# A change to a kernel

A Trainium2 kernel in Tile for eight cores. Each change is traced through the code before it is run; then its result is given, and at the end why.

## The inputs

From the reference program:

~~~python
kernel_name = 'mk_prb_d1_jaxref_r8_dca872'
_drawn_inputs = setup_float32
def setup_float32(seed: int=0):
    np.random.seed(seed)
    _w = jnp.asarray
    def _L0_attn_setup():
        import jax, jax.numpy as jnp
        import numpy as np
        EMB = 128
        HEADS = 16
        HEAD_SIZE = EMB // HEADS
        B, T = (2, 256)
        key = jax.random.key(0)
        k1, k2, k3 = jax.random.split(key, 3)
        x = jax.random.normal(k1, (B, T, EMB), dtype=jnp.float32)
        w_qkv = jax.random.normal(k2, (EMB, 3 * EMB), dtype=jnp.float32) * EMB ** (-0.5)
        w_proj = jax.random.normal(k3, (EMB, EMB), dtype=jnp.float32) * EMB ** (-0.5)
        b_proj = jnp.zeros((EMB,), dtype=jnp.float32)
        return {'x': x, 'w_qkv': w_qkv, 'w_proj': w_proj, 'b_proj': b_proj}
    _L0_attn_in = _L0_attn_setup()
    def _L0_ffn_setup():
        import jax, jax.numpy as jnp
        import numpy as np
        HIDDEN = 128
        INTER = 512
        N_EXPERTS = 8
        TOP_K = 2
        INIT_STD = 0.02
        key = jax.random.key(0)
        ks = jax.random.split(key, 6)
        x = jax.random.normal(ks[0], (2, 128, HIDDEN), dtype=jnp.float32)
        Wg = jax.random.normal(ks[1], (N_EXPERTS, HIDDEN), dtype=jnp.float32) * INIT_STD
        W1 = jax.random.normal(ks[2], (N_EXPERTS, HIDDEN, INTER), dtype=jnp.float32) * INIT_STD
        b1 = jnp.zeros((N_EXPERTS, INTER), dtype=jnp.float32)
        W2 = jax.random.normal(ks[3], (N_EXPERTS, INTER, HIDDEN), dtype=jnp.float32) * INIT_STD
        b2 = jnp.zeros((N_EXPERTS, HIDDEN), dtype=jnp.float32)
        return {'x': x, 'Wg': Wg, 'W1': W1, 'b1': b1, 'W2': W2, 'b2': b2}
    _L0_ffn_in = _L0_ffn_setup()
    _d = {'L0_attn_x': _L0_attn_in['x'], 'L0_attn_w_qkv': _L0_attn_in['w_qkv'], 'L0_attn_w_proj': _L0_attn_in['w_proj'], 'L0_attn_b_proj': _L0_attn_in['b_proj'], 'L0_ffn_Wg': _L0_ffn_in['Wg'], 'L0_ffn_W1': _L0_ffn_in['W1'], 'L0_ffn_b1': _L0_ffn_in['b1'], 'L0_ffn_W2': _L0_ffn_in['W2'], 'L0_ffn_b2': _L0_ffn_in['b2']}
    _x0 = _d['L0_attn_x']
    _d['L0_attn_x'] = jax.random.normal(jax.random.fold_in(jax.random.key(0), 1), (4, 1024, 128), dtype=_x0.dtype)
    del _x0
    return _d
def setup_float32(seed=0):
    import zlib
    import numpy as np
    out = dict(_drawn_inputs(seed))
    spreads = {'L0_attn_b_proj': (0.0, 0.1), 'L0_ffn_b1': (0.0, 0.483), 'L0_ffn_b2': (0.0, 0.1)}
    factors = {}
    for name, (base, spread) in spreads.items():
        noise = np.random.default_rng([zlib.crc32(name.encode()), seed]).standard_normal(out[name].shape)
        drawn = base * np.exp(spread * noise) if base else spread * noise
        out[name] = jnp.asarray(drawn.astype(out[name].dtype))
    for name, factor in factors.items():
        out[name] = (out[name] * factor).astype(out[name].dtype)
    return out
def setup_inputs():
    return {k: jnp.asarray(v).astype(jnp.bfloat16) for k, v in setup_float32(0).items()}
~~~

## The kernel

This version passes the check below.

~~~python
import concourse.bass as bass
import concourse.tile as tile
from concourse import mybir
from concourse.masks import make_identity
BF = mybir.dt.bfloat16
F32 = mybir.dt.float32
ACTF = mybir.ActivationFunctionType
ALU = mybir.AluOpType
ET = mybir.EngineType
PSUM = bass.MemoryType.PSUM
SCALE = 8 ** -0.5
def input_shard_spec():
    return {"L0_attn_x": (("core_a", "core_b"), None, None)}
def kernel(tc, ins, outs):
    nc = tc.nc
    x = ins["L0_attn_x"]
    wqkv, wproj, bproj = ins["L0_attn_w_qkv"], ins["L0_attn_w_proj"], ins["L0_attn_b_proj"]
    Wg, W1, b1, W2, b2 = (ins["L0_ffn_" + k] for k in ("Wg", "W1", "b1", "W2", "b2"))
    out = outs[0]
    par_sp = nc.sync.partition_id() % 2
    par_v = nc.vector.partition_id() % 2
    import contextlib
    with contextlib.ExitStack() as st:
        cst = st.enter_context(tc.tile_pool(name="cst", bufs=1))
        wk = st.enter_context(tc.tile_pool(name="wk", bufs=1))
        pp = st.enter_context(tc.tile_pool(name="pp", bufs=4))
        sm = st.enter_context(tc.tile_pool(name="sm", bufs=2))
        psS = st.enter_context(tc.tile_pool(name="psS", bufs=2, space=PSUM))
        psA = st.enter_context(tc.tile_pool(name="psA", bufs=2, space=PSUM))
        xin = cst.tile([128, 8, 128], BF, name="xin")
        xv = x[0].rearrange("(j p) c -> p j c", p=128)
        nc.sync.dma_start(out=xin[:, 0:4, :], in_=xv[:, 0:4, :])
        nc.scalar.dma_start(out=xin[:, 4:8, :], in_=xv[:, 4:8, :])
        wq = cst.tile([128, 384], BF, name="wq")
        nc.sync.dma_start(out=wq[:], in_=wqkv[:, :])
        wg = cst.tile([8, 128], BF, name="wg")
        nc.scalar.dma_start(out=wg[:], in_=Wg[:, :])
        wp = cst.tile([128, 128], BF, name="wp")
        nc.scalar.dma_start(out=wp[:], in_=wproj[:, :])
        b2p = cst.tile([9, 128], BF, name="b2p")
        nc.sync.dma_start(out=b2p[0:8, :], in_=b2[:, :])
        nc.sync.dma_start(out=b2p[8:9, :], in_=bproj[:].unsqueeze(0))
        b1t = cst.tile([128, 8, 4], BF, name="b1t")
        nc.sync.dma_start(out=b1t[:], in_=b1.rearrange("e (p k) -> p e k", k=4), allow_slow_non_contiguous=True)
        xo = cst.tile([128, 4, 128], BF, name="xo")
        xov = x[0].rearrange("(c p two) d -> two p c d", p=128, two=2)
        nc.sync.dma_start(out=xo[:], in_=xov[bass.ds(par_sp, 1), :, :, :].squeeze(0))
        w1 = cst.tile([128, 8, 512], BF, name="w1")
        w2 = cst.tile([128, 8, 4, 128], BF, name="w2")
        for g in range(2):
            nc.sync.dma_start(out=w1[:, 4 * g:4 * g + 4, :], in_=W1[4 * g:4 * g + 4].rearrange("e h i -> h e i"))
            nc.sync.dma_start(out=w2[:, 4 * g:4 * g + 4], in_=W2[4 * g:4 * g + 4].rearrange("e (p k) h -> p e k h", k=4))
        ident = cst.tile([128, 128], BF, name="ident")
        make_identity(nc, ident[:])
        vz = cst.tile([128, 8, 16, 32], BF, name="vz")
        nc.gpsimd.memset(vz[:].bitcast(F32), 0.0)
        oz = cst.tile([128, 4, 4, 8], BF, name="oz")
        nc.gpsimd.memset(oz[:], 0.0)
        for j in range(4):
            nc.gpsimd.memset(oz[:, j, j, :], 1.0)
        km = cst.tile([128, 4], F32, name="km")
        kmi = cst.tile([128, 4, 4], F32, name="kmi")
        nc.gpsimd.memset(kmi[:], 1.0)
        nc.gpsimd.affine_select(out=kmi[:], in_=kmi[:], pattern=[[-8, 4], [-32, 4]], compare_op=ALU.is_ge, fill=0.0, base=0, channel_multiplier=1)
        nc.gpsimd.affine_select(out=kmi[:], in_=kmi[:], pattern=[[8, 4], [32, 4]], compare_op=ALU.is_ge, fill=0.0, base=7, channel_multiplier=-1)
        nc.vector.tensor_reduce(out=km[:], in_=kmi[:], axis=mybir.AxisListType.X, op=ALU.add)
        iot = cst.tile([128, 130], F32, name="iot")
        nc.gpsimd.iota(iot[:], pattern=[[1, 130]], base=0, channel_multiplier=-1, allow_small_or_imprecise_dtypes=True)
        msk = cst.tile([128, 64], BF, name="msk")
        nc.vector.tensor_scalar(out=msk[:], in0=iot[:].rearrange("p (q two) -> p two q", two=2)[:, bass.ds(par_v, 1), 0:64].squeeze(1),
                                scalar1=0.0, scalar2=None, op0=ALU.is_ge)
        ioe = cst.tile([128, 8], F32, name="ioe")
        nc.gpsimd.iota(ioe[:], pattern=[[1, 8]], base=0, channel_multiplier=0, allow_small_or_imprecise_dtypes=True)
        mhalf = cst.tile([128, 8], F32, name="mhalf")
        nc.gpsimd.memset(mhalf[:], -0.5)
        tA = cst.tile([128, 512], F32, name="tA")
        tB = cst.tile([128, 512], F32, name="tB")
        tC = cst.tile([128, 512], BF, name="tC")
        tD = cst.tile([128, 512], BF, name="tD")
        nc.gpsimd.memset(tA[:], 1.4)
        nc.gpsimd.memset(tB[:], 0.5)
        nc.gpsimd.memset(tD[:], 0.5)
        nc.gpsimd.tensor_tensor(out=tC[:], in0=tA[:], in1=tB[:], op=ALU.pow)
        nc.gpsimd.tensor_tensor(out=tC[:], in0=tA[:,0:1].to_broadcast([128,512]), in1=tD[:], op=ALU.pow)
        nc.gpsimd.tensor_tensor(out=tC[:], in0=tC[:], in1=tD[:], op=ALU.mult)
        nc.gpsimd.tensor_tensor(out=tC[:,0:256], in0=tC[:,0:256], in1=tD[:,0:256], op=ALU.mult)
        nc.gpsimd.tensor_scalar(out=tC[:], in0=tD[:], scalar1=tA[:,0:1], scalar2=tA[:,1:2], op0=ALU.is_equal, op1=ALU.mult)
        nc.gpsimd.tensor_scalar(out=tC[:], in0=tD[:], scalar1=tA[:,0:1], scalar2=tA[:,1:2], op0=ALU.add, op1=ALU.mult)
        nc.gpsimd.tensor_copy(out=tC[:], in_=tD[:])
        nc.vector.tensor_tensor(out=tC[:], in0=tC[:], in1=tD[:], op=ALU.mult)
        nc.vector.tensor_scalar(out=tC[:], in0=tD[:], scalar1=tA[:,0:1], scalar2=tA[:,1:2], op0=ALU.is_equal, op1=ALU.mult)
        nc.vector.tensor_scalar(out=tC[:], in0=tD[:], scalar1=tA[:,0:1], scalar2=None, op0=ALU.is_equal)
        nc.vector.tensor_scalar(out=tC[:], in0=tD[:], scalar1=1.0, scalar2=2.0, op0=ALU.is_equal, op1=ALU.mult)
        stt = cst.tile([128, 8, 6], F32, name="stt")
        mv = cst.tile([128, 8, 2], F32, name="mv")
        rs = cst.tile([128, 8], F32, name="rs")
        xn = cst.tile([128, 8, 128], BF, name="xn")
        for j in range(8):
            nc.vector.bn_stats(out=stt[:, j, :], in_=xin[:, j, :])
        for j in range(8):
            nc.vector.bn_aggr(out=mv[:, j, :], in_=stt[:, j, :])
        ve = cst.tile([128, 8], F32, name="ve")
        nc.vector.tensor_scalar(out=ve[:], in0=mv[:, :, 1], scalar1=1e-5, scalar2=None, op0=ALU.add)
        nc.gpsimd.tensor_tensor(out=rs[:], in0=ve[:], in1=mhalf[:], op=ALU.pow)
        for j in range(8):
            nc.vector.tensor_scalar(out=xn[:, j, :], in0=xin[:, j, :], scalar1=mv[:, j, 0:1], scalar2=rs[:, j:j + 1],
                                    op0=ALU.subtract, op1=ALU.mult)
        xnT = cst.tile([128, 1024], BF, name="xnT")
        tp = psA.tile([128, 1024], BF, name="tp", tag="acc")
        for j in range(8):
            nc.tensor.transpose(tp[:, 128 * j:128 * (j + 1)], xn[:, j, :], ident[:])
        nc.vector.tensor_copy(out=xnT[:, 0:512], in_=tp[:, 0:512])
        nc.scalar.copy(out=xnT[:, 512:1024], in_=tp[:, 512:1024])
        xq = cst.tile([128, 512], BF, name="xq")
        nc.vector.tensor_copy(out=xq[:], in_=xnT[:].rearrange("c (n two) -> c two n", two=2)[:, bass.ds(par_v, 1), :].squeeze(1))
        wgT = cst.tile([128, 8], BF, name="wgT")
        tg = psA.tile([128, 8], BF, name="tg", tag="acc")
        nc.tensor.transpose(tg[:], wg[:], ident[0:8, 0:8])
        nc.vector.tensor_copy(out=wgT[:], in_=tg[:])
        qT = cst.tile([128, 512], BF, name="qT")
        kT = cst.tile([128, 1024], BF, name="kT")
        kz = cst.tile([128, 4, 1024], BF, name="kz")
        pk = psS.tile([128, 3, 512], F32, name="pk", tag="S")
        for h in range(2):
            nc.tensor.matmul(pk[:, h, :], lhsT=wq[:, 128:256], rhs=xnT[:, 512 * h:512 * (h + 1)], start=True, stop=True)
        nc.tensor.matmul(pk[:, 2, :], lhsT=wq[:, 0:128], rhs=xq[:], start=True, stop=True)
        nc.vector.tensor_copy(out=kT[:, 0:512], in_=pk[:, 0, :])
        nc.scalar.copy(out=kT[:, 512:1024], in_=pk[:, 1, :])
        nc.scalar.copy(out=qT[:], in_=pk[:, 2, :])
        for j in range(4):
            nc.vector.tensor_scalar(out=kz[:, j, :], in0=kT[:], scalar1=km[:, j:j + 1], scalar2=None, op0=ALU.mult)
        pv = psS.tile([128, 3, 512], F32, name="pv", tag="S")
        for kb in range(8):
            nc.tensor.matmul(pv[:, kb // 4, 128 * (kb % 4):128 * (kb % 4 + 1)], lhsT=xnT[:, 128 * kb:128 * (kb + 1)],
                             rhs=wq[:, 256:384], start=True, stop=True)
        vzv = vz[:].rearrange("p k (i j) w -> p k i j w", j=4)
        for j in range(4):
            for hf in range(2):
                nc.vector.tensor_copy(
                    out=vzv[:, 4 * hf:4 * hf + 4, :, j, 8 * j:8 * j + 8].rearrange("p k i d -> p (k i) d"),
                    in_=pv[:, hf, :].rearrange("p (ki j d) -> p ki j d", j=4, d=8)[:, :, j, :])
        pg = psA.tile([128, 4, 8], F32, name="pg", tag="acc")
        for c in range(4):
            nc.tensor.matmul(pg[:, c, :], lhsT=xq[:, 128 * c:128 * (c + 1)], rhs=wgT[:], start=True, stop=True)
        lg = cst.tile([128, 4, 8], F32, name="lg")
        nc.vector.tensor_copy(out=lg[:], in_=pg[:])
        mx = cst.tile([128, 4, 8], F32, name="mx")
        mi = cst.tile([128, 4, 8], mybir.dt.uint32, name="mi")
        for c in range(4):
            nc.vector.max(out=mx[:, c, :], in_=lg[:, c, :])
            nc.vector.max_index(out=mi[:, c, :], in_max=mx[:, c, :], in_values=lg[:, c, :])
        mif = cst.tile([128, 4, 2], F32, name="mif")
        nc.vector.tensor_copy(out=mif[:], in_=mi[:, :, 0:2])
        dl = cst.tile([128, 4], F32, name="dl")
        nc.vector.tensor_tensor(out=dl[:], in0=mx[:, :, 1], in1=mx[:, :, 0], op=ALU.subtract)
        ed = cst.tile([128, 4], F32, name="ed")
        nc.scalar.activation(out=ed[:], in_=dl[:], func=ACTF.Exp)
        wt = cst.tile([128, 4, 2], F32, name="wt")
        e1 = cst.tile([128, 4], F32, name="e1")
        nc.vector.tensor_scalar(out=e1[:], in0=ed[:], scalar1=1.0, scalar2=None, op0=ALU.add)
        nc.vector.reciprocal(out=wt[:, :, 0], in_=e1[:])
        nc.vector.tensor_tensor(out=wt[:, :, 1], in0=wt[:, :, 0], in1=ed[:], op=ALU.mult)
        gt = cst.tile([128, 4, 9], F32, name="gt")
        nc.gpsimd.memset(gt[:], 1.0)
        oh = cst.tile([128, 4, 8], F32, name="oh")
        for c in range(4):
            nc.vector.tensor_scalar(out=oh[:, c, :], in0=ioe[:], scalar1=mif[:, c, 0:1], scalar2=wt[:, c, 0:1], op0=ALU.is_equal, op1=ALU.mult)
            nc.vector.tensor_scalar(out=gt[:, c, 0:8], in0=ioe[:], scalar1=mif[:, c, 1:2], scalar2=wt[:, c, 1:2], op0=ALU.is_equal, op1=ALU.mult)
        nc.vector.tensor_tensor(out=gt[:, :, 0:8], in0=gt[:, :, 0:8], in1=oh[:], op=ALU.add)
        gb = cst.tile([128, 4, 9], BF, name="gb")
        nc.vector.tensor_copy(out=gb[:], in_=gt[:])
        gT = cst.tile([9, 512], BF, name="gT")
        tgt = psA.tile([9, 512], BF, name="tgt", tag="acc")
        for c in range(4):
            nc.tensor.transpose(tgt[:, 128 * c:128 * (c + 1)], gb[:, c, :], ident[:])
        nc.vector.tensor_copy(out=gT[:], in_=tgt[:])
        b1f = cst.tile([128, 8, 4], F32, name="b1f")
        nc.vector.tensor_copy(out=b1f[:], in_=b1t[:])
        ym = cst.tile([128, 4, 128], F32, name="ym")
        nc.vector.tensor_copy(out=ym[:], in_=xo[:])
        yb = cst.tile([128, 4, 128], BF, name="yb")
        def sets_of(c):
            if c == 0:
                banks = [([(4 * i + 2 * u, 0, 2, 0), (4 * i + 2 * u + 1, 0, 2, 192)], 384) for u in range(2) for i in range(4)]
                groups = [banks]
            elif c == 1:
                groups = [[([(4 * i + j, 0, 4, 0)], 448) for j in range(4) for i in range(4)]]
            elif c == 2:
                groups = [[([(4 * i + j, 0, 4, 0)], 512) for j in range(4) for i in range(4)],
                          [([(4 * i + 2 * u, 4, 6, 0), (4 * i + 2 * u + 1, 4, 6, 192)], 384) for u in range(2) for i in range(4)]]
            else:
                groups = [[([(4 * i + j, 0, 4, 0)], 512) for j in range(4) for i in range(4)],
                          [([(4 * i + j, 4, 8, 0)], 448) for j in range(4) for i in range(4)]]
            res = []
            for g in groups:
                for a in range(0, len(g), 3):
                    res.append(g[a:a + 3])
            return res
        def pieces(c, bank):
            r = []
            for (h, k0, k1, col) in bank[0]:
                for kb in range(k0, k1):
                    n = 64 if kb == 2 * c + 1 else 128
                    r.append((h, kb, col, n))
                    col += n
            return r
        def do_S(c, s):
            ps = psS.tile([128, 3, 512], F32, name="ps", tag="S")
            lists = [pieces(c, b) for b in s]
            for k in range(max(map(len, lists))):
                for b, l in enumerate(lists):
                    if k < len(l):
                        h, kb, col, n = l[k]
                        i, j = h // 4, h % 4
                        nc.tensor.matmul(ps[:, b, col:col + n], lhsT=kz[32 * i:32 * i + 32, j, 128 * kb:128 * kb + 128],
                                         rhs=qT[32 * i:32 * i + 32, 128 * c + 128 - n:128 * c + 128], start=True, stop=True)
            return ps
        def do_exp(c, s, ps):
            w = s[0][1]
            pt = pp.tile([128, 3, 512], BF, name="pt", tag="pt")
            nc.scalar.activation(out=pt[:, 0:len(s), 0:w], in_=ps[:, 0:len(s), 0:w], func=ACTF.Exp, scale=SCALE)
            nb = len(s)
            offs = [col for (h, kb, col, n) in pieces(c, s[0]) if kb >= 2 * c]
            for o in offs:
                v = pt[:, 0:nb, o:o + 64]
                nc.vector.tensor_tensor(out=v, in0=v, in1=msk[:].unsqueeze(1).broadcast_to([128, nb, 64]), op=ALU.mult)
            return pt
        started = {}
        def do_PV(c, s, pt, acc, last):
            lists = [pieces(c, b) for b in s]
            for k in range(max(map(len, lists))):
                for b, l in enumerate(lists):
                    if k < len(l):
                        h, kb, col, n = l[k]
                        i, j = h // 4, h % 4
                        for (o, lw) in ((0, vz[:, kb, h, :]), (128, oz[:, j].rearrange("p a d -> p (a d)"))):
                            first = (c, i) not in started
                            started[(c, i)] = 1
                            nc.tensor.matmul(acc[32 * i:32 * i + 32, o + 128 - n:o + 128], lhsT=lw, rhs=pt[:, b, col:col + n],
                                             start=first, stop=False, skip_group_check=True, tile_position=(0, 32 * i))
        def attn_chunks(chunks, after=None):
            todo = [(c, s) for c in chunks for s in sets_of(c)]
            ps_next = do_S(*todo[0])
            acc = None
            for n, (c, s) in enumerate(todo):
                ps = ps_next
                if n == 0 or todo[n - 1][0] != c:
                    acc = psA.tile([128, 512], F32, name="acc", tag="acc")
                pt = do_exp(c, s, ps)
                if n + 1 < len(todo):
                    ps_next = do_S(*todo[n + 1])
                do_PV(c, s, pt, acc, False)
                if n + 1 == len(todo) or todo[n + 1][0] != c:
                    rec = sm.tile([128, 128], F32, name="rec")
                    on = sm.tile([128, 128], BF, name="on")
                    nc.vector.reciprocal(out=rec[:], in_=acc[:, 128:256])
                    nc.vector.tensor_tensor(out=on[:], in0=acc[:, 0:128], in1=rec[:], op=ALU.mult)
                    pj = psA.tile([128, 128], F32, name="pj", tag="acc")
                    nc.tensor.matmul(pj[:], lhsT=gT[:, 128 * c:128 * c + 128], rhs=b2p[:], start=True, stop=False)
                    nc.tensor.matmul(pj[:], lhsT=on[:], rhs=wp[:], start=False, stop=True)
                    nc.vector.tensor_tensor(out=ym[:, c, :], in0=ym[:, c, :], in1=pj[:], op=ALU.add)
        def moe():
            for e in range(8):
                g = pp.tile([128, 4, 512], BF, name="g", tag="g", bufs=2)
                for hf in range(2):
                    ph = psS.tile([128, 3, 512], F32, name="ph", tag="S")
                    for q in range(2):
                        ic = 2 * hf + q
                        nc.tensor.matmul(ph[:, q, :], lhsT=w1[:, e, :].rearrange("h (p k) -> h k p", k=4)[:, ic, :], rhs=xq[:], start=True, stop=True)
                    for q in range(2):
                        ic = 2 * hf + q
                        nc.scalar.activation(out=g[:, ic, :], in_=ph[:, q, :], func=ACTF.Gelu, bias=b1f[:, e, ic:ic + 1])
                po = psA.tile([128, 4, 128], F32, name="po", tag="acc")
                for c in range(4):
                    for ic in range(4):
                        nc.tensor.matmul(po[:, c, :], lhsT=g[:, ic, 128 * c:128 * c + 128], rhs=w2[:, e, ic, :], start=(ic == 0), stop=(ic == 3))
                for c in range(4):
                    nc.vector.scalar_tensor_tensor(out=ym[:, c, :], in0=po[:, c, :], scalar=gt[:, c, e:e + 1], in1=ym[:, c, :], op0=ALU.mult, op1=ALU.add)
        attn_chunks([0, 1, 2])
        moe()
        attn_chunks([3])
        nc.vector.tensor_copy(out=yb[:], in_=ym[:])
        every = cst.tile([128, 8, 4, 128], BF, name="every")
        with tc.collective(replica_groups=[list(range(8))], shared_outs=[every[:]], sems=1) as cc:
            (recv,) = cc.sems
            inc = cc.remote_dma_broadcast_einops(every[:], yb[:], remote_sem=recv, repeat="R p c f -> S p R c f")
            cc.wait_inc(recv, inc, acquire=[every[:]])
        for b in range(4):
            ov = out[b].rearrange("(c p two) d -> two p c d", p=128, two=2)
            for t in range(2):
                nc.sync.dma_start(out=ov[t], in_=every[:, 2 * b + t])
~~~

## The check

Each version is built for the chip and then run in the instruction-level simulator with its race detector on. The run must end, and the outputs must be finite and agree with the reference within bounds. A version can fail by a data race, a semaphore race, a deadlock, NaN or inf, wrong values, a read of memory that it has not written, or a refusal by the build. The simulator fills memory that was never written with NaN and refuses most reads of bytes that still belong to an earlier tile. Tile gives a tile its slot at its first write; tiles of one tag take their slots in the order in which the code first writes them, while other ready work may be reordered; a deadlock over slots is found when the kernel is built. The race detector takes semaphore waits and drains, with what follows from them, as order. Queue order serves between TensorE's matmuls and transposes, except in the row-tile case below; on another engine it does not order a compute instruction's write after an earlier compute instruction's read, whatever the distance. It also counts as data races, when nothing orders them, two engines on one PSUM bank and 32-partition quadrant, reads included; two matmuls from different row tiles of one tiling mode into one bank and quadrant; and two Pool instructions in which different Q7 cores both read or both write the same 16 partitions, the cores being counted from each operand's start partition. A wait on an engine's compute instruction covers its earlier compute instructions. Most reads of SBUF or PSUM bytes last written under another tensor's name are refused, padding included.

## Change 1, to the kernel above

~~~diff
--- before.py
+++ after.py
@@ -80,14 +80,12 @@
         nc.gpsimd.memset(tA[:], 1.4)
         nc.gpsimd.memset(tB[:], 0.5)
         nc.gpsimd.memset(tD[:], 0.5)
-        nc.gpsimd.tensor_tensor(out=tC[:], in0=tA[:], in1=tB[:], op=ALU.pow)
-        nc.gpsimd.tensor_tensor(out=tC[:], in0=tA[:,0:1].to_broadcast([128,512]), in1=tD[:], op=ALU.pow)
-        nc.gpsimd.tensor_tensor(out=tC[:], in0=tC[:], in1=tD[:], op=ALU.mult)
-        nc.gpsimd.tensor_tensor(out=tC[:,0:256], in0=tC[:,0:256], in1=tD[:,0:256], op=ALU.mult)
+        nc.gpsimd.tensor_tensor(out=tC[:], in0=tD[:], in1=tD[:], op=ALU.mult)
+        nc.gpsimd.tensor_tensor(out=tC[:,0:256], in0=tD[:,0:256], in1=tD[:,0:256], op=ALU.mult)
         nc.gpsimd.tensor_scalar(out=tC[:], in0=tD[:], scalar1=tA[:,0:1], scalar2=tA[:,1:2], op0=ALU.is_equal, op1=ALU.mult)
         nc.gpsimd.tensor_scalar(out=tC[:], in0=tD[:], scalar1=tA[:,0:1], scalar2=tA[:,1:2], op0=ALU.add, op1=ALU.mult)
         nc.gpsimd.tensor_copy(out=tC[:], in_=tD[:])
-        nc.vector.tensor_tensor(out=tC[:], in0=tC[:], in1=tD[:], op=ALU.mult)
+        nc.vector.tensor_tensor(out=tC[:], in0=tD[:], in1=tD[:], op=ALU.mult)
         nc.vector.tensor_scalar(out=tC[:], in0=tD[:], scalar1=tA[:,0:1], scalar2=tA[:,1:2], op0=ALU.is_equal, op1=ALU.mult)
         nc.vector.tensor_scalar(out=tC[:], in0=tD[:], scalar1=tA[:,0:1], scalar2=None, op0=ALU.is_equal)
         nc.vector.tensor_scalar(out=tC[:], in0=tD[:], scalar1=1.0, scalar2=2.0, op0=ALU.is_equal, op1=ALU.mult)
@@ -101,7 +99,7 @@
             nc.vector.bn_aggr(out=mv[:, j, :], in_=stt[:, j, :])
         ve = cst.tile([128, 8], F32, name="ve")
         nc.vector.tensor_scalar(out=ve[:], in0=mv[:, :, 1], scalar1=1e-5, scalar2=None, op0=ALU.add)
-        nc.gpsimd.tensor_tensor(out=rs[:], in0=ve[:], in1=mhalf[:], op=ALU.pow)
+        nc.scalar.activation(out=rs[:], in_=ve[:], func=ACTF.Ln); nc.scalar.activation(out=rs[:], in_=rs[:], func=ACTF.Exp, scale=-0.5)
         for j in range(8):
             nc.vector.tensor_scalar(out=xn[:, j, :], in0=xin[:, j, :], scalar1=mv[:, j, 0:1], scalar2=rs[:, j:j + 1],
                                     op0=ALU.subtract, op1=ALU.mult)
~~~

### Trace

1. The diff in order.
 - Hunk 1a: two Pool `pow` calls go, one reading `tA` and `tB`, one a broadcast of `tA` and `tD`, both writing `tC`.
 - Hunk 1b: the two Pool `mult` calls that read `tC` and `tD` now read `tD` twice; outputs stay `tC[:]` and `tC[:,0:256]`.
 - Hunk 1c: the first DVE `mult` into `tC` reads `tD` twice.
 - Hunk 2: `rs = pow(ve, mhalf)` on Pool becomes two ScalarE instructions, `Ln` from `ve` into `rs`, then `Exp` with `scale=-0.5` from `rs` into `rs`. No PSUM, pool tag or explicit semaphore is touched.

2. Hunk 1a: does a later line need what the removed lines wrote? The first new write is `out=tC[:], in0=tD[:], in1=tD[:]`, covering all 512 columns. The removed `pow` results were overwritten in `tC` before use outside this block, and no line after the block reads `tC`. `tB` keeps its `memset(tB[:], 0.5)` and loses its only reader. It is a `bufs=1` tile of its own tag, so no later tile waits for its slot. A written tile without a reader already occurs: the final `tC` is one.

3. Hunk 1b: who writes the operands? `nc.gpsimd.memset(tD[:], 0.5)` fills [128, 512] under the name `tD` before the first multiply. `tC` is no longer read here, so no unwritten byte is involved. Values are 0.25 throughout, finite. Both inputs are bf16 in SBUF starting at partition 0, legal for Pool.

4. Do consecutive Pool writes to `tC` clash between Q7 cores? Every operand starts at partition 0, so core k handles partitions 16k to 16k+15 in the memset, both multiplies, both `tensor_scalar` calls and the copy. No two different cores share 16 partitions. The write-after-write edges on `tC` are tracked by the framework from tile accesses.

5. Hunk 1c: the DVE multiply writes `tC` after Pool's `tensor_copy(out=tC[:], in_=tD[:])`. Formerly it also read `tC`; does losing that read lose the order? The output still overlaps `tC`, so a write-after-write edge to Pool remains, and `tD` is a read of Pool's memset. Both DVE inputs start in quadrant 0, so the hang condition over differing quadrants is not met. The remaining readers of `tA[:,0:1]` and `tA[:,1:2]` still follow `memset(tA[:], 1.4)`.

6. Hunk 2, producers: `ve` is [128, 8] F32, written entirely by DVE from `mv[:, :, 1]`, all eight j being filled by `bn_aggr`. `Ln` writes all of `rs`; `Exp` reads those same 8 columns. First consumer j=0 reads `rs[:, 0:1]`, middle j=4 `rs[:, 4:5]`, last j=7 `rs[:, 7:8]`: all written.

7. Does `Exp` see the finished `Ln`, on one engine, in place? ScalarE is strict FIFO, which is not completion. The access history carries a read-after-write edge on `rs`, for which a wait is emitted; DVE then has an edge to the later writer, `Exp`. Inside `Exp`, input and output coincide element for element, so no overlap shift arises.

8. Values: the Trainium skill (ScalarE: Activation LUTs) states `out = func(scale * in + bias)`, so the result is exp(-0.5·ln ve), ve to the power -0.5. Inputs are standard normal rows of 128, so variance is near 1 and `ve` is at least 1e-5: Ln is finite. The same skill bounds exp at about 187 ULP over [-10,10], some 2e-5 relative, far below the bf16 rounding of `xn`.

9. Is a table set a problem? The skill says a back-end pass loads the set before each activation that needs it, and a set with both exp and ln exists. Default bias is the form already used by `ed`. FP32 SBUF operands are legal for ScalarE.

10. Can a cycle form? The chain is DVE `ve`, ACT `Ln`, ACT `Exp`, DVE `xn`, PE transposes, then ACT `copy` of `tp`. The earlier ACT work is DMA issue only, which does not depend on `rs`. Every edge points forward. `mhalf` is left written and unread, like `tB`.

11. Weighing: no fault appeared on any schedule. The riskiest new access is the in-place `Exp` on `rs` right behind `Ln`, closed by the tracked dependency on `rs[:]`. The kernel is forecast to pass with negligible numerical change.

Verdict before the run: it passes the check (chance of passing: 95 in 100).

### Result

The version passed the check.

## Why change 1 passed

A near version read memory that it had not written, or went out of bounds:

~~~text
concourse.bass_interp.WorkerFailure: Worker process crashed during simulation: 1 (exit code 1), 2 (exit code 1), 3 (exit code 1), 4 (exit code 1), 5 (exit code 1), 6 (exit code 1), 8 (exit code 1)
Worker 1 raised RuntimeError: Attempt to read data for sbuf tensor tC_167 (id: 26) accessed memory that's uninitialized
(The other workers' errors are in this exception's `raised`, and on stderr.)
~~~

From that version to this one:

~~~diff
--- before.py
+++ after.py
@@ -81,10 +81,10 @@
         nc.gpsimd.memset(tB[:], 0.5)
         nc.gpsimd.memset(tD[:], 0.5)
-        nc.gpsimd.tensor_tensor(out=tC[:], in0=tC[:], in1=tD[:], op=ALU.mult)
-        nc.gpsimd.tensor_tensor(out=tC[:,0:256], in0=tC[:,0:256], in1=tD[:,0:256], op=ALU.mult)
+        nc.gpsimd.tensor_tensor(out=tC[:], in0=tD[:], in1=tD[:], op=ALU.mult)
+        nc.gpsimd.tensor_tensor(out=tC[:,0:256], in0=tD[:,0:256], in1=tD[:,0:256], op=ALU.mult)
         nc.gpsimd.tensor_scalar(out=tC[:], in0=tD[:], scalar1=tA[:,0:1], scalar2=tA[:,1:2], op0=ALU.is_equal, op1=ALU.mult)
         nc.gpsimd.tensor_scalar(out=tC[:], in0=tD[:], scalar1=tA[:,0:1], scalar2=tA[:,1:2], op0=ALU.add, op1=ALU.mult)
         nc.gpsimd.tensor_copy(out=tC[:], in_=tD[:])
-        nc.vector.tensor_tensor(out=tC[:], in0=tC[:], in1=tD[:], op=ALU.mult)
+        nc.vector.tensor_tensor(out=tC[:], in0=tD[:], in1=tD[:], op=ALU.mult)
         nc.vector.tensor_scalar(out=tC[:], in0=tD[:], scalar1=tA[:,0:1], scalar2=tA[:,1:2], op0=ALU.is_equal, op1=ALU.mult)
         nc.vector.tensor_scalar(out=tC[:], in0=tD[:], scalar1=tA[:,0:1], scalar2=None, op0=ALU.is_equal)
~~~

The easiest place to break was the scratch tile `tC`. The two removed Pool `pow` calls were its first writers, and the passing kernel's next line, `in0=tC[:], in1=tD[:], op=ALU.mult`, read what they had written. With the calls gone, `tC` has no producer before that line.

The new line is `out=tC[:], in0=tD[:], in1=tD[:]`. It reads only `tD`, filled by `nc.gpsimd.memset(tD[:], 0.5)`, and writes all 512 columns of `tC`. The second Pool multiply and the DVE multiply also read `tD` alone.

The near version kept `in0=tC[:]` there. Its run stopped with "Attempt to read data for sbuf tensor tC_167 ... uninitialized". The message names the tensor, not the instruction, but only the first Pool multiply can be meant: nothing writes `tC` before it, and every later read of `tC` follows its write of all 512 columns. The deciding rule, that most reads of never-written bytes are refused, this multiply's among them, comes from the check and this message. `tC` is never used for the output, so the values there do not matter.

The other risk, `rs` by `Ln` then `Exp`, holds: `ve` is written in full first, Tile tracks the in-place read, and exp(-0.5·ln ve) equals the former power.

The trace in hindsight. The forecast was right. Steps 2 and 3 decided it: they asked what the removed `pow` calls had supplied, and found that the first new write covers all of `tC` from `tD` alone. Step 6 did the same for `rs`, and step 8 for its values.

The recount agrees: 187 ULP is about 2.2e-5, eight columns of `rs` are written and read, and `tB` and `mhalf` each lose their only reader.

The result settles the doubts about the in-place `Exp`, the accuracy of `Ln`, for which step 8 gave only finiteness, and the unread tiles, for the simulator only. Behaviour on a chip was not run.

To carry over. When warm-up or scratch instructions are deleted, check whether a deleted line was the first writer of a tile that a remaining line reads as an input, even if the result is never used.
